# A change to a kernel

A Trainium2 kernel in raw Bass. Each change is traced through the code before it is run; then its result is given, and at the end why.

## The inputs

The reference program's inputs, by name, type and shape:

~~~text
L0_attn_hidden_states: float32 [2, 1024, 1024]
L0_attn_Wqkv: float32 [3072, 1024]
L0_attn_q_ln_w: float32 [1024]
L0_attn_q_ln_b: float32 [1024]
L0_attn_k_ln_w: float32 [1024]
L0_attn_k_ln_b: float32 [1024]
L0_attn_Wout: float32 [1024, 1024]
L0_ffn_weight_real: float32 [1024, 1024]
L0_ffn_bias: float32 [1024]
~~~

## The kernel

This version passes the check below. Parts that the changes do not touch are left out, as marked.

~~~python
from contextlib import ExitStack
import concourse.bass as bass
from concourse import mybir
F32, F16, BF16, U16 = mybir.dt.float32, mybir.dt.float16, mybir.dt.bfloat16, mybir.dt.uint16
ALU = mybir.AluOpType
ACT = mybir.ActivationFunctionType
AX = mybir.AxisListType.X
P = 128
BATCH, SEQ, DM = 2, 1024, 1024
HEADS, DH = 32, 32
TOK = BATCH * SEQ
NT = TOK // P
KT = DM // P
QT = SEQ // P
HALF = 512
LN_EPS = 1e-5
CLIP = 8.0
SX = 256.0
SW = 256.0
GH = 4
NG = HEADS // GH
GROUPS = BATCH * NG
RING = 2
def ready(n, ring=RING):
    return n + 1 + ring
def slot_free(n):
    return n + 1
def stored(j):
    return 16 * j + 16
def tile_loop(eng, step):
    step(0, 0, 0, first=True)
    with eng.Fori(0, NT // 2 - 1) as it:
        step(it * 2 + 1, 1, it)
        step(it * 2 + 2, 0, it + 1)
    step(NT - 1, 1, NT // 2 - 1)
def staggered_loop(eng, step):
    for t in range(2):
        step(t, t, 0, t)
    with eng.Fori(1, NT // 2 - 1) as it:
        for p in range(2):
            step(it * 2 + p, p, it, None)
    for t in range(NT - 2, NT):
        step(t, t % 2, t // 2, t)
def build_program(nc, x, wqkv_t, wout_t, wffn_t, ffn_bias, q_w, q_b, k_w, k_b,
                  ident_h, ident_b, mask_nat, mask_tr, q_fill, k_fill, k_extra, out):
    q_scr = nc.dram_tensor("q_scr", [HEADS, 2 * DH, TOK], F16, kind="Internal").ap()
    k_scr = nc.dram_tensor("k_scr", [HEADS, 2 * DH, TOK], F16, kind="Internal").ap()
    v_scr = nc.dram_tensor("v_scr", [NT, P, HEADS * DH], F32, kind="Internal").ap()
    s_scr = nc.dram_tensor("s_scr", [2 * GROUPS, GH, HALF], F32, kind="Internal").ap()
    r_scr = nc.dram_tensor("r_scr", [2 * GROUPS, GH, HALF], F32, kind="Internal").ap()
    base_scr = nc.dram_tensor("base_scr", [NT, P, DM], F32, kind="Internal").ap()
    ctx = ExitStack()
    with ctx:
        WORDS = 52864
        arena = ctx.enter_context(nc.sbuf_tensor("arena", [P, WORDS], F32))
        small = ctx.enter_context(nc.sbuf_tensor("small", [P, 288], F32))
        def f32(at, n):
            return arena[:, at:at + n]
        def f16(at, n):
            return arena[:, at:at + n // 2].bitcast(F16)
# ... lines 61 to 66 left out
        START = at
# ... lines 68 to 96 left out
        STACKS = 3
# ... lines 98 to 100 left out
        PSLOTS = 4
        PW = GH * HALF
# ... lines 103 to 105 left out
        vg = [f32(at + s * DM, DM).rearrange("p (t j d) -> p t j d", t=QT, j=GH) for s in range(2)]; at += 2 * DM
        os_sb = [f32(at + s * DM, DM).rearrange("p (a q) -> p a q", a=2) for s in range(2)]; at += 2 * DM
        rb = [os_sb[s][:, 1, :] for s in range(2)]
        ot_at = [W1_AT + s * DM for s in range(12)] + [at + s * DM for s in range(2)]
        at += 2 * DM
        assert at <= W0_AT and W1_AT + 12 * DM <= stack_at[0]
        ot_at += [vst_at + s * DM for s in range(2)]
        ot = [f16(a, 2 * SEQ).rearrange("p (s t) -> p s t", s=2) for a in ot_at]
# ... lines 114 to 134 left out
        ps = ctx.enter_context(nc.psum_tensor("ps", [P, 8, HALF], F32))
        def banks(b, n):
            return ps[:, b:b + n, :].rearrange("p b n -> p (b n)")
        def bank16(b):
            return ps[:, b, :].bitcast(F16)
        def sem(name):
            return ctx.enter_context(nc.semaphore(name))
# ... lines 142 to 148 left out
        t_st = [sem(f"t_st{s}") for s in range(2)]
        v_st = [sem(f"v_st{s}") for s in range(2)]
        v_ld = [sem(f"v_ld{s}") for s in range(2)]
        stack_ld = [sem(f"stack_ld{s}") for s in range(STACKS)]
# ... lines 153 to 158 left out
        r_ld = sem("r_ld")
# ... lines 160 to 197 left out
        add_done = sem("add_done")
        pv_done = sem("pv_done")
        o_out = sem("o_out")
        s_out = sem("s_out")
        rec_done = sem("rec_done")
        on_done = sem("on_done")
        oh_done = sem("oh_done")
        ol_done = sem("ol_done")
# ... lines 206 to 210 left out
        F, Q, K, V, WO = range(5)
        LNQ = {Q: "q", K: "k"}
        PIECES = []
        for j in range(GH):
            PIECES += [(j, [(0, 0, P, 0), (1, 0, 2 * P, P)]), (j, [(2, 0, 3 * P, 0)]), (j, [(3, 0, 4 * P, 0)])]
        NA = len(PIECES)
# ... lines 217 to 220 left out
        ROWB, ROWA = 2, NA + 3
        ITEMS = len(PIECES) + 2
        RB = 3
        NATB, TRB, O_BANK, S_BANK = (4, 5, 6), (7, 0, 1), 2, 3
        CHUNKS = [(0, t) for t in range(QT // 2)] + [(1, t) for t in range(QT)]
        NC = len(CHUNKS)
        QB_END = (QT // 2 - 1, NC - 1)
        def span(c):
            qb, t = CHUNKS[c]
            at = max(0, P * t - HALF * qb)
            return qb, t, at, HALF - at
        NATS = [4, 3, 3, 2, 5, 4, 4, 4, 5, 4, 2, 2]
        assert sum(NATS) == ITEMS
        PV_AFTER = {(1, 0): [-2], (2, 0): [-1], (2, 3): [0], (4, 2): [1], (5, 2): [2], (6, 2): [3],
                    (7, 1): [4], (8, 1): [5], (8, 3): [6], (10, 0): [7, 8], (11, 2): [9]}
        def due(c, j):
            return sum(NATS[:c]) + NATS[c] * (j + 1) // GH
        DIRECT = [qb == 0 or t == 0 for qb, t in CHUNKS]
        ADDS = QT - 2
        def adds_for(k):
            n, (qb, t) = k // NC, CHUNKS[k % NC]
            return ADDS * n + (max(1, t - 1) if qb == 1 and t > 0 else 0)
        V_FIRST = NT - 4
        def use(s, pos):
            return ITEMS * s + pos - (1 if s or pos > ROWB else 0)
        def piece_at(pos):
            return PIECES[pos - (pos > ROWB) - (pos > ROWA)]
        def due_in_v(t, k):
            return (ITEMS * ((t - V_FIRST) * (KT - 1) + k + 1)) // ((NT - V_FIRST) * (KT - 1))
        def blk_no(n, qb):
            return 2 * n + qb
        def need(eng, s, v):
            if v > 0:
                eng.wait_ge(s, v)
        SCALE = float(DH) ** -0.5
# ... lines 256 to 268 left out
        def stack_loaded(n):
            return 16 * 7 * (n // STACKS + 1)
        def load_vg(eng, n):
            b, g = n // NG, n % NG
            eng.dma_start(vg[n % 2].rearrange("p t j d -> p t (j d)"),
                          v_scr[b * QT:(b + 1) * QT, :, g * GH * DH:(g + 1) * GH * DH]
                          .rearrange("t p c -> p t c")).then_inc(v_ld[n % 2], 16)
        block = ctx.enter_context(nc.Block())
        @block.sync
        def _(sp):
            def load_x(t, p, j):
                sp.wait_ge(xn_done, slot_free(t))
                sp.dma_start(xc[p], x[bass.ds(t * P, P), :]).then_inc(x_ld[p], 16)
            def load_w(blk, t, p, j):
                sp.wait_ge(w_hi, slot_free(t + NT * (blk - 1)))
                sp.wait_ge(w_lo, slot_free(t + NT * (blk - 1)))
                sp.dma_start(stage[p], w_src[blk][bass.ds(j * P, P), p * HALF:(p + 1) * HALF])\
                  .then_inc(w_ld[p], 16)
            def store_base(t, p):
                sp.wait_ge(mm_out, ready(t))
                sp.dma_start(base_scr[bass.ds(t, 1), :, :].rearrange("o p n -> p (o n)"), fb[p])\
                  .then_inc(base_st[p], 16)
# ... lines 291 to 319 left out
            def store_v(t, p):
                sp.wait_ge(mm_out, ready(t + NT * V))
                sp.dma_start(v_scr[bass.ds(t, 1), :, :].rearrange("o p n -> p (o n)"),
                             vst[p]).then_inc(v_st[p], 16)
            def row_a_in(n):
                sp.wait_ge(nat_out, use(n, ROWA) + 1 + RB)
                sp.dma_start(qs[n % STACKS][P - 1:P, 0], row_a[n % 2][0:16, :]).then_inc(rowa_ld, 16)
            def row_b_in(n):
                sp.wait_ge(nat_out, (use(n + 1, ROWB) if n < GROUPS - 1 else use(GROUPS, 0)) + 1 + RB)
                sp.dma_start(qs[n % STACKS][P - 1:P, 1], row_b[n % 2][0:16, :]).then_inc(rowb_ld, 16)
            def sums_out(m):
                sp.wait_ge(s_out, m + 1)
                sp.dma_start(s_scr[m], os_sb[m % 2][0:P:DH, 1, :]).then_inc(s_st, 16)
                sp.wait_ge(s_st, 16 * (m + 1))
                need(sp, rec_done, m - 1)
                sp.dma_start(rin[m % 2], s_scr[m].rearrange("j (a q) -> (j a) q", q=16)).then_inc(s_ld, 16)
            def recips_in(m):
                sp.wait_ge(rec_done, m + 1)
                sp.dma_start(r_scr[m].rearrange("j (a q) -> (j a) q", q=16), rout[m % 2]).then_inc(r_st, 16)
                sp.wait_ge(r_st, 16 * (m + 1))
                need(sp, on_done, m - 1)
                for j in range(GH):
                    sp.dma_start(rb[m % 2][j * DH:(j + 1) * DH, :], r_scr[m, j].partition_broadcast(DH))\
                      .then_inc(r_ld, 16)
            def load_base(t, p):
                need(sp, c_out, t - 1)
                sp.dma_start(basec[p], base_scr[t]).then_inc(base_ld[p], 16)
                sp.dma_start(xres[p], x[t * P:(t + 1) * P, :]).then_inc(base_ld[p], 16)
            def store_out(t, p):
                sp.wait_ge(c_out, t + 1)
                sp.dma_start(out[t * P:(t + 1) * P, :], outc[p]).then_inc(out_st[p], 16)
            for t in range(2):
                load_w(WO, t, t, 0)
            for s in range(2):
                sp.wait_ge(t_st[s], stored(NT))
            for s in range(STACKS):
                sp.dma_start(qs[s][3 * DH:P].rearrange("p a j t -> p (a j t)"), q_fill).then_inc(fill_ld, 16)
# ... lines 357 to 359 left out
                load_stack(sp, n)
            store_v(0, 0)
            for t in range(2, NT):
                load_w(WO, t, t % 2, t // 2)
                store_v(t - 1, 1 - t % 2)
            row_a_in(0)
            store_v(NT - 1, 1)
            sp.wait_ge(mm_done, NT * 4)
            for n in range(2):
                for s in range(2):
                    sp.wait_ge(v_st[s], stored(QT // 2))
                load_vg(sp, n)
            for n in range(GROUPS):
                row_b_in(n)
                if n > 0:
                    sums_out(blk_no(n - 1, 1))
                    if n == 1:
                        for s in range(2):
                            sp.wait_ge(v_st[s], stored(NT // 2))
                    if n < GROUPS - 1:
                        load_vg(sp, n + 1)
                    if n + 2 < GROUPS:
                        sp.wait_ge(st_done, NC * GH * n)
                        load_stack(sp, n + 2)
                if n < GROUPS - 1:
                    row_a_in(n + 1)
                if n > 0:
                    recips_in(blk_no(n - 1, 1))
                sums_out(blk_no(n, 0))
                recips_in(blk_no(n, 0))
            sp.wait_ge(st_done, NC * GH * (GROUPS - 2))
            for t in range(2):
                load_base(t, t)
            sp.wait_ge(st_done, NC * GH * (GROUPS - 1))
            sp.dma_start(bias, ffn_bias.partition_broadcast(P)).then_inc(bias_ld, 16)
            sums_out(blk_no(GROUPS - 1, 1))
            recips_in(blk_no(GROUPS - 1, 1))
            for t in range(2, NT):
                load_base(t, t % 2)
                store_out(t - 2, t % 2)
            for t in range(NT - 2, NT):
                store_out(t, t % 2)
            for p in range(2):
                sp.wait_ge(out_st[p], 16 * (NT // 2))
        @block.gpsimd
        def _(pool):
            for s in (rstd_done, lo_done):
                pool.sem_inc(s, RING)
            for col, value in ((expo, -0.5), (eps_x, LN_EPS), (eps_qk, LN_EPS * (SX * SW) ** 2),
                               (plus_sx, SX), (minus_sx, -SX)):
                nc.gpsimd.memset(col, value).then_inc(setup, 1)
            pool.wait_ge(setup, 5)
            def variance_plus(g, p, eps):
                pool.wait_ge(stats, ready(g))
                nc.gpsimd.tensor_tensor(var_eps[p], mv[p][:, 1:2], eps, ALU.add).then_inc(ve_done, 1)
                pool.wait_ge(ve_done, g + 1)
            def f_step(t, p):
                variance_plus(t, p, eps_x)
                nc.gpsimd.tensor_tensor(plain[p], var_eps[p], expo, ALU.pow).then_inc(pow_done, 1)
                pool.wait_ge(pow_done, t + 1)
                pool.wait_ge(xn_done, slot_free(t))
                nc.gpsimd.tensor_tensor(minus[p], plain[p], minus_sx, ALU.mult)
                nc.gpsimd.tensor_tensor(rs[p], plain[p], plus_sx, ALU.mult).then_inc(nb_part, 1)
                pool.wait_ge(nb_part, t + 1)
                nc.gpsimd.tensor_tensor(nb[p], mv[p][:, 0:1], minus[p], ALU.mult).then_inc(rstd_done, 1)
            for t in range(2):
                f_step(t, t)
            for j in range(1, KT // 2):
                pool.wait_ge(abs_done, j + 1)
                if j > 1:
                    pool.wait_ge(asump_done, j - 1)
                nc.gpsimd.tensor_tensor(asum[0], wf[0] if j == 1 else asum[0], wf[j], ALU.add)\
                  .then_inc(asump_done, 1)
            with pool.Fori(1, NT // 2) as i:
                for p in range(2):
                    f_step(i * 2 + p, p)
            for blk in (Q, K):
                def qk_step(t, p, j, first=False):
                    g, q = t + NT * blk, t + NT * (blk - 1)
                    variance_plus(g, p, eps_qk)
                    pool.wait_ge(u_done, slot_free(q))
                    nc.gpsimd.tensor_tensor(rs[p], var_eps[p], expo, ALU.pow).then_inc(rstd_done, 1)
                    pool.wait_ge(hi_done, ready(q))
                    nc.gpsimd.tensor_tensor(qhl[p][:, :, 1, :],
                                            u[p].rearrange("p (h d) -> p h d", h=HEADS),
                                            qhl[p][:, :, 0, :], ALU.subtract).then_inc(lo_done, 1)
                tile_loop(pool, qk_step)
            def o_norm(n, qb):
                m = blk_no(n, qb)
                pool.wait_ge(r_ld, 16 * GH * (m + 1))
                o = os_sb[m % 2][:, 0, :]
                nc.gpsimd.tensor_tensor(o, o, rb[m % 2], ALU.mult).then_inc(on_done, 1)
            def o_low(n, qb):
                m = blk_no(n, qb)
                pool.wait_ge(oh_done, m + 1)
                part = [ot[n][:, s, qb * HALF:(qb + 1) * HALF] for s in range(2)]
                nc.gpsimd.tensor_tensor(part[1], os_sb[m % 2][:, 0, :], part[0], ALU.subtract).then_inc(ol_done, 1)
            def add_in(n, c):
                qb, t, at, w = span(c)
                k = n * NC + c
                pool.wait_ge(exp_done, GH * (k + 1))
                if t == 2:
                    need(pool, pv_done, n * NC)
                need(pool, add_done, adds_for(k) - 1)
                former = p32[(k - 1) % PSLOTS] if t == 2 else acc[:, :, at:HALF]
                nc.gpsimd.tensor_tensor(acc[:, :, at:HALF], former, p32[k % PSLOTS][:, :, 0:w], ALU.add)\
                  .then_inc(add_done, 1)
            for n in range(GROUPS):
                for c in range(NC):
                    if not DIRECT[c] and CHUNKS[c][1] > 1:
                        add_in(n, c)
                    if n > 0:
                        if c == 0:
                            o_norm(n - 1, 0)
                        if c == 2:
                            o_low(n - 1, 0)
                        if c == 6:
                            o_norm(n - 1, 1)
                        if c == 9:
                            o_low(n - 1, 1)
            for qb in range(2):
                o_norm(GROUPS - 1, qb)
                o_low(GROUPS - 1, qb)
            pool.wait_ge(bias_ld, 16)
            for t in range(NT):
                p = t % 2
                pool.wait_ge(base_ld[p], 32 * (t // 2 + 1))
                nc.gpsimd.tensor_tensor(basec[p], basec[p], xres[p], ALU.add).then_inc(xres_done, 1)
                pool.wait_ge(xres_done, t + 1)
                nc.gpsimd.tensor_tensor(basec[p], basec[p], bias, ALU.add).then_inc(resid_done, 1)
        @block.scalar
        def _(act):
            for s in (w_hi, xn_done, xh_done, xth_out, hi_done, qt_out):
                act.sem_inc(s, RING)
            for s in (*t_st, *v_st):
                act.sem_inc(s, 16)
            def split_hi(blk, t, p, j):
                act.wait_ge(w_ld[p], j * 16 + (16 * KT * (blk - 1) + 16))
                nc.scalar.activation(wsl[blk % 2][:, bass.ds(j, 1), 0, p * HALF:(p + 1) * HALF]
                                     .rearrange("p o n -> p (o n)"), stage[p], ACT.Copy, scale=SW)\
                  .then_inc(w_hi, 1)
            def xt_high(t, p):
                act.wait_ge(xt_done, ready(t))
                nc.scalar.activation(xnt[:, bass.ds(t, 1), :, 0, :].rearrange("p o k c -> p (o k) c"),
                                     bank16(4 + 2 * p).rearrange("p (k t) -> p k t", k=KT), ACT.Copy)\
                  .then_inc(xth_out, 1)
            def normalize_x(t, p, j):
                act.wait_ge(x_ld[p], j * 16 + 16)
                act.wait_ge(rstd_done, ready(t))
                act.wait_ge(xl_done, slot_free(t))
                nc.scalar.activation(u[p], xc[p], ACT.Identity, bias=nb[p], scale=rs[p])\
                  .then_inc(xn_done, 1)
                act.wait_ge(xn_done, ready(t))
                act.wait_ge(xt_done, slot_free(t))
                nc.scalar.activation(xh[p], u[p], ACT.Copy).then_inc(xh_done, 1)
            for t in range(2):
                normalize_x(t, t, 0)
            for j in range(KT):
                act.wait_ge(wf_ld[j], 16)
                nc.scalar.activation(wsl[F][:, j, 0, :], wf[j], ACT.Sign).then_inc(sign_done, 1)
            xt_high(0, 0)
            act.wait_ge(asump_done, KT // 2 - 1)
            act.wait_ge(asumv_done, KT // 2 - 1)
            for t in range(2):
                split_hi(Q, t, t, 0)
            with act.Fori(1, NT // 2) as j:
                for p in range(2):
                    xt_high(j * 2 + p - 1, 1 - p)
                    split_hi(Q, j * 2 + p, p, j)
                    normalize_x(j * 2 + p, p, j)
            xt_high(NT - 1, 1)
            def turn_out(scr, q, t, p, stores):
                act.wait_ge(qt_done, ready(q))
                act.wait_ge(t_st[p], stored(stores))
                half = HEADS // 4
                for c in range(2):
                    ins = nc.scalar.activation(
                        tbuf[p][:, c * half:(c + 1) * half, :],
                        bank16(4 + 2 * p + c).rearrange("p (j t) -> p j t", t=P), ACT.Copy)
                ins.then_inc(qt_out, 1)
                act.wait_ge(qt_out, ready(q))
                dst = scr.rearrange("h r t -> (h r) t").rearrange("(j p) t -> p j t", p=P)
                act.dma_start(dst[:, :, bass.ds(t * P, P)], tbuf[p]).then_inc(t_st[p], 16)
            for s in range(2):
                act.wait_ge(base_st[s], stored(NT // 2))
            for blk in (Q, K):
                act.wait_ge(mm_done, NT * blk)
                def qk_step(t, p, j, first=False):
                    q = t + NT * (blk - 1)
                    split_hi(blk + 1, t, p, j)
                    if not first:
                        before = (j if p else j - 1) + NT // 2 * (blk - 1)
                        turn_out({Q: q_scr, K: k_scr}[blk], q - 1, t - 1, 1 - p, before)
                    elif blk == K:
                        turn_out(q_scr, NT - 1, NT - 1, 1, NT // 2 - 1)
                    act.wait_ge(u_done, ready(q))
                    act.wait_ge(qt_done, slot_free(q))
                    nc.scalar.activation(qhl[p][:, :, 0, :],
                                         u[p].rearrange("p (h d) -> p h d", h=HEADS),
                                         ACT.Copy).then_inc(hi_done, 1)
                tile_loop(act, qk_step)
            act.wait_ge(mm_done, NT * V)
            for t in range(NT):
                p, j = t % 2, t // 2
                split_hi(WO, t, p, j)
                if t == 0:
                    turn_out(k_scr, 2 * NT - 1, NT - 1, 1, NT - 1)
            def exps(n, c, j):
                k = n * NC + c
                x = GH * k + j
                w = span(c)[3]
                if j == 0:
                    need(act, pv_done, k - PSLOTS + 1)
                    need(act, add_done, adds_for(k - PSLOTS))
                act.wait_ge(st_done, x + 1)
                nc.scalar.activation(p32[k % PSLOTS][:, j, 0:w], ps[:, TRB[x % RB], 0:w],
                                     ACT.Exp, scale=SCALE).then_inc(exp_done, 1)
            def os_copy(n, qb):
                m = blk_no(n, qb)
                act.wait_ge(pv_done, n * NC + QB_END[qb] + 1)
                need(act, ol_done, m - 1)
                nc.scalar.activation(os_sb[m % 2][:, 0, :], ps[:, O_BANK, :], ACT.Copy).then_inc(o_out, 1)
                nc.scalar.activation(os_sb[m % 2][:, 1, :], ps[:, S_BANK, :], ACT.Copy).then_inc(s_out, 1)
            def o_high(n, qb):
                m = blk_no(n, qb)
                act.wait_ge(on_done, m + 1)
                nc.scalar.activation(ot[n][:, 0, qb * HALF:(qb + 1) * HALF], os_sb[m % 2][:, 0, :], ACT.Copy)\
                  .then_inc(oh_done, 1)
            act.wait_ge(mm_done, NT * 4)
            act.wait_ge(w_lo, ready(NT * 4 - 1))
            for s in range(2):
                act.wait_ge(v_st[s], stored(NT // 2))
            for n in range(GROUPS):
                for c in range(NC):
                    for j in range(GH):
                        exps(n, c, j)
                        if n > 0:
                            if (c, j) == (0, 3):
                                o_high(n - 1, 0)
                            if (c, j) == (2, 0):
                                os_copy(n - 1, 1)
                            if (c, j) == (8, 1):
                                o_high(n - 1, 1)
                        if (c, j) == (6, 2):
                            os_copy(n, 0)
            o_high(GROUPS - 1, 0)
            os_copy(GROUPS - 1, 1)
            o_high(GROUPS - 1, 1)
        @block.vector
        def _(dve):
            for s in (w_lo, stats, xl_done, xtl_out, mm_out, u_done):
                dve.sem_inc(s, RING)
            dve.sem_inc(nat_out, RB)
            for s in base_st:
                dve.sem_inc(s, 16)
            nc.vector.memset(ones_w, SW).then_inc(ones_v, 1)
            nc.vector.memset(ones, 1.0).then_inc(ones_set, 1)
            def split_lo(blk, t, p, j):
                dve.wait_ge(w_hi, ready(t + NT * (blk - 1)))
                part = [wsl[blk % 2][:, bass.ds(j, 1), s, p * HALF:(p + 1) * HALF]
                        .rearrange("p o n -> p (o n)") for s in range(2)]
                nc.vector.scalar_tensor_tensor(part[1], stage[p], SW, part[0], ALU.mult, ALU.subtract)\
                  .then_inc(w_lo, 1)
            def statistics(g, p, between):
                for c in range(2):
                    ins = nc.vector.bn_stats(bst[p][:, 6 * c:6 * c + 6], xc[p][:, c * HALF:(c + 1) * HALF])
                ins.then_inc(bn_part, 1)
                dve.wait_ge(bn_part, g + 1)
                dve.wait_ge(rstd_done, slot_free(g))
                between()
                nc.vector.bn_aggr(mv[p], bst[p]).then_inc(stats, 1)
            def f_out(t, p, j):
                dve.wait_ge(mm_done, t + 1)
                dve.wait_ge(base_st[p], stored(j))
                nc.vector.tensor_tensor(fb[p], banks(2 * p, 2), alpha, ALU.mult).then_inc(mm_out, 1)
            def xt_low(t, p):
                dve.wait_ge(xt_done, ready(t))
                nc.vector.tensor_copy(xnt[:, bass.ds(t, 1), :, 1, :].rearrange("p o k c -> p (o k) c"),
                                      bank16(5 + 2 * p).rearrange("p (k t) -> p k t", k=KT))\
                  .then_inc(xtl_out, 1)
            def x_low(t, p):
                dve.wait_ge(xh_done, ready(t))
                nc.vector.tensor_tensor(xl[p], u[p], xh[p], ALU.subtract).then_inc(xl_done, 1)
            def f_step(t, p, j, last=False):
                xt_low(t - 1, 1 - p)
                if last:
                    split_lo(Q, t, p, j)
                else:
                    dve.wait_ge(x_ld[1 - p], (j + p) * 16 + 16)
                    statistics(t + 1, 1 - p, lambda: split_lo(Q, t, p, j))
                x_low(t, p)
                f_out(t - 2, p, j - 1)
            for t in range(2):
                dve.wait_ge(x_ld[t], 16)
                statistics(t, t, lambda: None)
            for t in range(2):
                x_low(t, t)
            xt_low(0, 0)
            for j in range(KT):
                dve.wait_ge(sign_done, j + 1)
                nc.vector.scalar_tensor_tensor(wf[j], wf[j], -1.0, wf[j], ALU.mult, ALU.max)\
                  .then_inc(abs_done, 1)
                if j == KT // 2:
                    dve.wait_ge(x_ld[0], 32)
                    statistics(2, 0, lambda: None)
            for j in range(KT // 2 + 1, KT):
                dve.wait_ge(abs_done, j + 1)
                if j > KT // 2 + 1:
                    dve.wait_ge(asumv_done, j - KT // 2 - 1)
                nc.vector.tensor_tensor(asum[1], wf[KT // 2] if j == KT // 2 + 1 else asum[1], wf[j],
                                        ALU.add).then_inc(asumv_done, 1)
            for t in range(2):
                split_lo(Q, t, t, 0)
            dve.wait_ge(alpha_sum, 1)
            nc.vector.tensor_scalar(alpha, banks(2, 2), 1.0 / (DM * SX), None, ALU.mult)\
              .then_inc(alpha_set, 1)
            dve.wait_ge(alpha_set, 1)
            with dve.Fori(1, NT // 2 - 1) as j:
                for p in range(2):
                    f_step(j * 2 + p, p, j)
            f_step(NT - 2, 0, NT // 2 - 1)
            f_step(NT - 1, 1, NT // 2 - 1, last=True)
            xt_low(NT - 1, 1)
            for p in range(2):
                f_out(NT - 2 + p, p, NT // 2 - 1)
            def clipped(g, p, dst):
                dve.wait_ge(mm_done, g + 1)
                lim = CLIP * SX * SW
                nc.vector.tensor_scalar(dst[p], banks(2 * p, 2), lim, -lim, ALU.min, ALU.max)\
                  .then_inc(mm_out, 1)
            dve.wait_ge(xn_done, ready(NT - 1))
            dve.wait_ge(bc_ld, 16 * 4)
            for blk in (Q, K):
                def qk_step(t, p, j, first=False):
                    g, q = t + NT * blk, t + NT * (blk - 1)
                    w, b = ln_w[LNQ[blk]], ln_b[LNQ[blk]]
                    clipped(g, p, xc)
                    dve.wait_ge(mm_out, ready(g))
                    statistics(g, p, lambda: split_lo(blk + 1, t, p, j))
                    dve.wait_ge(rstd_done, ready(g))
                    dve.wait_ge(lo_done, slot_free(q))
                    nc.vector.scalar_tensor_tensor(u[p], xc[p], mv[p][:, 0:1], w, ALU.subtract, ALU.mult)\
                      .then_inc(uw_done, 1)
                    dve.wait_ge(uw_done, q + 1)
                    nc.vector.scalar_tensor_tensor(u[p], u[p], rs[p], b, ALU.mult, ALU.add)\
                      .then_inc(u_done, 1)
                tile_loop(dve, qk_step)
            def maxima(s, pos):
                j, parts = piece_at(pos)
                dve.wait_ge(nat_done, use(s, pos) + 1)
                for i, key, width, col in parts:
                    at = j * 4 + (i if i < 4 else 16 + i - 4 if key == 0 else 32 + i - 4)
                    ins = nc.vector.tensor_reduce(negm[s % 2][:, at:at + 1],
                                                  ps[:, NATB[use(s, pos) % RB], col:col + width],
                                                  AX, ALU.max, negate=True)
                ins.then_inc(nat_out, 1)
            def both_halves(n):
                dve.wait_ge(nat_out, use(n, ITEMS - 1) + 1 + RB)
                nc.vector.tensor_tensor(negm[n % 2][:, 16:32], negm[n % 2][:, 16:32], negm[n % 2][:, 32:48],
                                        ALU.min).then_inc(negm_done, 1)
            def row_out(n, at, row, loads):
                dve.wait_ge(nat_done, at + 1)
                need(dve, loads, 16 * (n - 1))
                nc.vector.tensor_copy(row[n % 2][0:16, :], bank16(NATB[at % RB])[0:16, 0:P]).then_inc(nat_out, 1)
            def nat_item(s, pos):
                if pos == ROWB:
                    if s > 0:
                        row_out(s - 1, use(s, ROWB), row_b, rowb_ld)
                elif pos == ROWA:
                    row_out(s, use(s, ROWA), row_a, rowa_ld)
                else:
                    maxima(s, pos)
                    if pos == ITEMS - 1:
                        both_halves(s)
            for t in range(NT):
                p, j = t % 2, t // 2
                if t >= V_FIRST:
                    for pos in range(due_in_v(t, -1), due_in_v(t, KT - 2)):
                        nat_item(0, pos)
                dve.wait_ge(v_st[p], stored(j))
                clipped(t + NT * V, p, vst)
                split_lo(WO, t, p, j)
            def recips(n, qb):
                m = blk_no(n, qb)
                dve.wait_ge(s_ld, 16 * (m + 1))
                need(dve, r_st, 16 * (m - 1))
                nc.vector.reciprocal(rout[m % 2], rin[m % 2]).then_inc(rec_done, 1)
            dve.wait_ge(v_st[1], stored(NT // 2))
            for n in range(GROUPS):
                for pos in range(ITEMS):
                    if n < GROUPS - 1:
                        nat_item(n + 1, pos)
                    elif pos == 0:
                        row_out(n, use(GROUPS, 0), row_b, rowb_ld)
                    if pos == 16 and n > 0:
                        recips(n - 1, 1)
                    if pos == 31:
                        recips(n, 0)
            def c_out_step(t, p):
                dve.wait_ge(c_done, t + 1)
                dve.wait_ge(resid_done, t + 1)
                need(dve, out_st[p], 16 * (t // 2))
                nc.vector.scalar_tensor_tensor(outc[p], banks(4 + 2 * p, 2), 1.0 / (SX * SW), basec[p],
                                               ALU.mult, ALU.add).then_inc(c_out, 1)
            recips(GROUPS - 1, 1)
            c_out_step(0, 0)
            for t in range(1, NT):
                c_out_step(t, t % 2)
        @block.tensor
        def _(pe):
            for s in (xt_done, qt_done):
                pe.sem_inc(s, RING)
            pe.wait_ge(const_ld, 16 * 4)
            def turn_x(t, p):
                pe.wait_ge(xl_done, ready(t))
                pe.wait_ge(xth_out, slot_free(t))
                pe.wait_ge(xtl_out, slot_free(t))
                for c, part in enumerate((xh[p], xl[p])):
                    for k in range(KT):
                        ins = nc.tensor.transpose(bank16(4 + 2 * p + c)[:, k * P:(k + 1) * P],
                                                  part[:, k * P:(k + 1) * P], idh)
                ins.then_inc(xt_done, 1)
            def product(dst, lhs, wparts, passes, between=None):
                order = [(a, b) for a in range(2) for b in range(2) if (a, b) in passes]
                for k in range(KT):
                    for a, b in order:
                        for c in range(2):
                            ins = nc.tensor.matmul(dst[c], lhs(k, a),
                                                   wparts[:, k, b, c * HALF:(c + 1) * HALF],
                                                   start=(k == 0 and (a, b) == order[0]),
                                                   stop=(k == KT - 1 and (a, b) == order[-1]))
                    if between and k < KT - 1:
                        between(k)
                return ins
            THREE = ((0, 0), (0, 1), (1, 0))
            TWO = ((0, 0), (1, 0))
            def block_product(blk, t, p, between=None):
                pe.wait_ge(mm_out, slot_free(t + NT * blk))
                product([ps[:, 2 * p + c, :] for c in range(2)],
                        lambda k, a: xnt[:, bass.ds(t, 1), k, a, :].rearrange("p o c -> p (o c)"),
                        wsl[blk % 2], TWO if blk == F else THREE, between).then_inc(mm_done, 1)
            def f_product(t, p):
                pe.wait_ge(xth_out, ready(t))
                pe.wait_ge(xtl_out, ready(t))
                block_product(F, t, p)
            for t in range(2):
                turn_x(t, t)
            pe.wait_ge(sign_done, KT)
            f_product(0, 0)
            pe.wait_ge(ones_set, 1)
            pe.wait_ge(asump_done, KT // 2 - 1)
            pe.wait_ge(asumv_done, KT // 2 - 1)
            for c in range(2):
                for s in range(2):
                    ins = nc.tensor.matmul(ps[:, 2 + c, :], ones, asum[s][:, c * HALF:(c + 1) * HALF],
                                           start=(s == 0), stop=(s == 1))
            ins.then_inc(alpha_sum, 1)
            turn_x(2, 0)
            pe.wait_ge(alpha_set, 1)
            f_product(1, 1)
            with pe.Fori(1, NT // 2 - 1) as j:
                for p in range(2):
                    turn_x(j * 2 + p + 1, 1 - p)
                    f_product(j * 2 + p, p)
            turn_x(NT - 1, 1)
            f_product(NT - 2, 0)
            f_product(NT - 1, 1)
            def turn_qk(q, p):
                pe.wait_ge(lo_done, ready(q))
                pe.wait_ge(qt_out, slot_free(q))
                for m in range(HEADS // 2):
                    src = qhl[p][:, 2 * m:2 * m + 2, :, :].rearrange("p h s d -> p (h s d)")
                    ins = nc.tensor.transpose(bank16(4 + 2 * p + m // 8)[:, (m % 8) * P:(m % 8 + 1) * P],
                                              src, idh)
                ins.then_inc(qt_done, 1)
            for blk in (Q, K):
                pe.wait_ge(w_lo, ready(NT * blk - 1))
                def step(t, p, j, first=False):
                    block_product(blk, t, p)
                    if blk == K or not first:
                        turn_qk(t + (NT * (blk - 1) - 1), 1 - p)
                tile_loop(pe, step)
            def maxima(s, pos):
                j, parts = piece_at(pos)
                q, k = qs[s % STACKS], ks[s % STACKS]
                pe.wait_ge(nat_out, use(s, pos) + 1)
                for i, key, width, col in parts:
                    dst = ps[:, NATB[use(s, pos) % RB], col:col + width]
                    diagonal = key + width == P * (i + 1)
                    ins = nc.tensor.matmul(dst, q[0:P - 1, i // 4, j, i % 4 * P:(i % 4 + 1) * P], k[0:P - 1, j, key:key + width],
                                           start=True, stop=not diagonal)
                    if diagonal:
                        ins = nc.tensor.matmul(dst[:, width - P:width], idb, mnat, start=False, stop=True)
                ins.then_inc(nat_done, 1)
            def row(src, at):
                pe.wait_ge(nat_out, at + 1)
                nc.tensor.transpose(bank16(NATB[at % RB])[0:16, 0:P], src, idh).then_inc(nat_done, 1)
            def row_a_turn(n):
                pe.wait_ge(nat_out, use(n, NA) + 1 + RB)
                row(negm[n % 2][:, 0:16], use(n, ROWA))
            def row_b_turn(n, at):
                pe.wait_ge(negm_done, n + 1)
                row(negm[n % 2][:, 16:32], at)
            def nat_item(s, pos):
                if pos == ROWB:
                    if s > 0:
                        row_b_turn(s - 1, use(s, ROWB))
                elif pos == ROWA:
                    row_a_turn(s)
                else:
                    if pos == 0:
                        pe.wait_ge(stack_ld[s % STACKS], stack_loaded(s))
                    maxima(s, pos)
# ... lines 873 to 884 left out
                def between(k):
                    for pos in range(due_in_v(t, k - 1), due_in_v(t, k)):
                        nat_item(0, pos)
                block_product(V, t, t % 2, between)
            def scores(n, c, j):
                x = (n * NC + c) * GH + j
                qb, t, at, w = span(c)
                q, k = qs[n % STACKS], ks[n % STACKS]
                q0 = qb * HALF + at
                need(pe, exp_done, x - RB + 1)
                dst = ps[:, TRB[x % RB], 0:w]
                diagonal = q0 == P * t
                ins = nc.tensor.matmul(dst, k[:, j, t * P:(t + 1) * P], q[:, qb, j, at:at + w],
# ... lines 898 to 901 left out
            def with_v(k):
                n, c = k // NC, k % NC
                qb, t, at, w = span(c)
                first, last = t == 0, c == QB_END[qb]
                p, v = p32[k % PSLOTS], vg[n % 2]
                pe.wait_ge(exp_done, GH * (k + 1))
                if first:
                    need(pe, o_out, blk_no(n, qb))
                if c == 0:
                    pe.wait_ge(v_ld[n % 2], 16 * (n // 2 + 1))
                def dst(bank, j, at):
                    return ps[j * DH:(j + 1) * DH, bank, at:HALF]
                for j in range(GH):
                    ins = nc.tensor.matmul(dst(O_BANK, j, at), v[:, t, j, :], p[:, j, 0:w], start=first, stop=last)
                if first:
                    need(pe, s_out, blk_no(n, qb))
                if DIRECT[c]:
                    for j in range(GH):
                        ins = nc.tensor.matmul(dst(S_BANK, j, at), ones_w, p[:, j, 0:w],
                                               start=first, stop=last and qb == 0)
                if last and qb == 1:
                    pe.wait_ge(add_done, ADDS * (n + 1))
                    for j in range(GH):
                        ins = nc.tensor.matmul(dst(S_BANK, j, 0), ones_w, acc[:, j, :], start=False, stop=True)
                ins.then_inc(pv_done, 1)
            pe.wait_ge(mm_out, ready(NT * 4 - 1))
            pe.wait_ge(ones_v, 1)
            for n in range(GROUPS):
                pe.wait_ge(rowa_ld, 16 * (n + 1))
                for c in range(NC):
                    if c == QB_END[0] + 1:
                        pe.wait_ge(rowb_ld, 16 * (n + 1))
                    for j in range(GH):
                        scores(n, c, j)
                        if n < GROUPS - 1:
                            for pos in range(due(c, j - 1), due(c, j)):
                                nat_item(n + 1, pos)
                        elif (c, j) == (0, 0):
                            row_b_turn(n, use(GROUPS, 0))
                        for late in PV_AFTER.get((c, j), []):
                            if n > 0 or late >= 0:
                                with_v(n * NC + late)
            def out_product(t):
                need(pe, c_out, t - 1)
                i, b = t % QT, t // QT
                if i == 0:
                    pe.wait_ge(ol_done, 2 * NG * (b + 1))
                product([ps[:, 4 + 2 * (t % 2) + c, :] for c in range(2)],
                        lambda k, a: ot[b * NG + k][:, a, i * P:(i + 1) * P],
                        wo, THREE).then_inc(c_done, 1)
            pe.wait_ge(nat_out, use(GROUPS, 0) + 1 + RB)
            out_product(0)
            for k in range(GROUPS * NC - 2, GROUPS * NC):
                with_v(k)
            pe.wait_ge(exp_done, GROUPS * NC * GH)
            for t in range(1, NT):
                out_product(t)
_INS = ["L0_attn_hidden_states", "L0_attn_Wqkv", "L0_attn_Wout", "L0_ffn_weight_real", "L0_ffn_bias",
# ... lines 960 to 975 left out
    def bf(v):
        return (v.astype(np.float32).view(np.uint32) >> 16).astype(np.uint16)
    return {"ident_h": eye.astype(np.float16), "ident_b": bf(eye), "mask_nat": bf(nat),
            "mask_tr": bf(nat.T.copy()), "q_fill": q_fill, "k_fill": k_fill, "k_extra": k_extra}
def kernel(**inputs):
# ... lines 981 to 996 left out
    args = [nc.dram_tensor(f"in_{n}", v.shape, mybir.dt.from_np(v.dtype), kind="ExternalInput").ap()
            for n, v in arrays.items()]
    out = nc.dram_tensor("out_dram", (TOK, DM), F32, kind="ExternalOutput").ap()
# ... lines 1000 to 1003 left out
~~~

## The check

Each version is built for the chip and then run in the instruction-level simulator with its race detector on. The run must end, and the outputs must be finite and agree with the reference within bounds. A version can fail by a data race, a semaphore race, a deadlock, NaN or inf, wrong values, a read of memory that it has not written, or a refusal by the build. The simulator fills memory that was never written with NaN and refuses most reads of bytes that still belong to an earlier tile.

## Change 1, to the kernel above

~~~diff
--- before.py
+++ after.py
@@ -574,12 +574,11 @@
                 act.wait_ge(st_done, x + 1)
                 nc.scalar.activation(p32[k % PSLOTS][:, j, 0:w], ps[:, TRB[x % RB], 0:w],
                                      ACT.Exp, scale=SCALE).then_inc(exp_done, 1)
-            def os_copy(n, qb):
+            def o_copy(n, qb):
                 m = blk_no(n, qb)
                 act.wait_ge(pv_done, n * NC + QB_END[qb] + 1)
                 need(act, ol_done, m - 1)
                 nc.scalar.activation(os_sb[m % 2][:, 0, :], ps[:, O_BANK, :], ACT.Copy).then_inc(o_out, 1)
-                nc.scalar.activation(os_sb[m % 2][:, 1, :], ps[:, S_BANK, :], ACT.Copy).then_inc(s_out, 1)
             def o_high(n, qb):
                 m = blk_no(n, qb)
                 act.wait_ge(on_done, m + 1)
@@ -597,13 +596,13 @@
                             if (c, j) == (0, 3):
                                 o_high(n - 1, 0)
                             if (c, j) == (2, 0):
-                                os_copy(n - 1, 1)
+                                o_copy(n - 1, 1)
                             if (c, j) == (8, 1):
                                 o_high(n - 1, 1)
                         if (c, j) == (6, 2):
-                            os_copy(n, 0)
+                            o_copy(n, 0)
             o_high(GROUPS - 1, 0)
-            os_copy(GROUPS - 1, 1)
+            o_copy(GROUPS - 1, 1)
             o_high(GROUPS - 1, 1)
         @block.vector
         def _(dve):
@@ -744,6 +743,11 @@
                 dve.wait_ge(s_ld, 16 * (m + 1))
                 need(dve, r_st, 16 * (m - 1))
                 nc.vector.reciprocal(rout[m % 2], rin[m % 2]).then_inc(rec_done, 1)
+            def s_copy(n, qb):
+                m = blk_no(n, qb)
+                dve.wait_ge(pv_done, n * NC + QB_END[qb] + 1)
+                need(dve, on_done, m - 1)
+                nc.vector.tensor_copy(os_sb[m % 2][:, 1, :], ps[:, S_BANK, :]).then_inc(s_out, 1)
             dve.wait_ge(v_st[1], stored(NT // 2))
             for n in range(GROUPS):
                 for pos in range(ITEMS):
@@ -751,6 +755,10 @@
                         nat_item(n + 1, pos)
                     elif pos == 0:
                         row_out(n, use(GROUPS, 0), row_b, rowb_ld)
+                    if pos == due(2, 0) and n > 0:
+                        s_copy(n - 1, 1)
+                    if pos == due(6, 2):
+                        s_copy(n, 0)
                     if pos == 16 and n > 0:
                         recips(n - 1, 1)
                     if pos == 31:
@@ -761,6 +769,7 @@
                 need(dve, out_st[p], 16 * (t // 2))
                 nc.vector.scalar_tensor_tensor(outc[p], banks(4 + 2 * p, 2), 1.0 / (SX * SW), basec[p],
                                                ALU.mult, ALU.add).then_inc(c_out, 1)
+            s_copy(GROUPS - 1, 1)
             recips(GROUPS - 1, 1)
             c_out_step(0, 0)
             for t in range(1, NT):
~~~

### Trace

1. The hunks in order.
- Hunk 1: `os_copy` becomes `o_copy` on ScalarE. The copy of `S_BANK` (bank 3) into `os_sb[m % 2][:, 1, :]`, with `then_inc(s_out, 1)`, is removed.
- Hunk 2: the three call sites are renamed: (2,0), (6,2) and the tail.
- Hunk 3: a new `s_copy` on VectorE waits on `pv_done` and `on_done`, copies bank 3 to the same SBUF row and increments `s_out`.
- Hunk 4: `s_copy(n - 1, 1)` at `pos == due(2, 0)`, and `s_copy(n, 0)` at `pos == due(6, 2)`.
- Hunk 5: `s_copy(GROUPS - 1, 1)` before the last `recips`.

2. Constants. GROUPS = 2 * 8 = 16. CHUNKS holds 4 + 8, so NC = 12 and `QB_END` = (3, 11). NATS sums to 42 = ITEMS. `due(2, 0)` = 4 + 3 + 3*1//4 = 7. `due(6, 2)` = 21 + 4*3//4 = 24. Blocks m run from 0 to 31.

3. Operand legality. `nc.vector.tensor_copy(os_sb[m % 2][:, 1, :], ps[:, S_BANK, :])` is fp32, one PSUM input of 512 columns, with SBUF output. The Trainium skill's PSUM page lets VectorE read PSUM, and its write-dtype rule is not touched because the output is SBUF.

4. Bank 3 order. Could VectorE read bank 3 while TensorE writes it? The read waits for `pv_done` >= n*12 + QB_END + 1, the last product of the block. The next write of bank 3 sits behind `need(pe, s_out, blk_no(n, qb))`. For m = 0, `s_out` must reach 1 before block 1; for m = 15, 16 before block 16. Bank 2 is read by ScalarE under `o_out`. TensorE may write bank 2 while VectorE reads bank 3, but those are different banks. There is no collision.

5. Does VectorE get stuck at pos 7? On TensorE in group n > 0, (2,0) issues no nat item (`due(2, -1)` = 7, `due(2, 0)` = 7), then `with_v(12n - 1)`. Item 7 is issued at (2,1), so by the time VectorE has finished item 7 the product it wants is already issued. `with_v(12n)` at (2,3) needs `s_out` >= 2n. Before it TensorE issues items 7, 8 and 9, and item 9 only needs the bank of item 6. VectorE reaches item 7, copies and increments `s_out`. No cycle.

6. At pos 24: `due(6, 1)` = 23, so (6,2) issues item 23 and then `with_v(12n + 3)`, which gives `pv_done` = 12n + 4. Item 24 comes at (6,3). `with_v(12n + 4)` at (7,1) needs `s_out` >= 2n + 1 and stands behind items 24 to 26. Item 26 needs only item 23 evacuated. VectorE can reach the copy. In group 15 no nat items gate these positions, and `row_out` at pos 0 has its transpose issued at (0,0).

7. The wait on `on_done`. `need(dve, on_done, m - 1)` means that `o_norm` of block m - 2 has completed, which was the last reader of `rb[m % 2]`, the same bytes as row 1. For m = 2n it wants `o_norm(n - 1, 0)`, called by GpSimd at c == 0 of group n, fed by `recips(n - 1, 0)` at pos 31 of the previous group. For m = 2n - 1 it wants `o_norm(n - 2, 1)`, called at c == 6 of group n - 1. Both are available without this copy. The earlier DMA read of row 1 in `sums_out(m - 2)` precedes through `s_st`, `s_ld`, `rec_done`, `r_st` and `r_ld`. Row 1 is ordered.

8. Reciprocals. `recips(n - 1, 1)` at pos 16 needs `s_ld` of m = 2n - 1, which needs `s_out` = 2n from pos 7. `recips(n, 0)` at pos 31 needs the copy from pos 24. On SP, `recips_in(2n - 1)` comes before `sums_out(2n)`, and its `rec_done` comes from pos 16. Order is kept. At the tail, `s_copy(15, 1)` precedes `recips(15, 1)`.

9. What did the removed ScalarE copy also order? `o_norm` reads and writes row 0: `o = os_sb[m % 2][:, 0, :]`, and its only wait is `pool.wait_ge(r_ld, 16 * GH * (m + 1))`. Formerly `r_ld` led back through `rec_done` and `s_ld` to an `s_out` raised by ScalarE behind its row 0 copy; the skill calls the ScalarE queue strict FIFO. Now `s_out` comes from VectorE, which waits on `pv_done` and `on_done` but never on `o_out`. Does another path cover row 0?

10. Even blocks, m = 2n. `o_norm(n, 0)` follows `add_in(n, 11)`, which waits `exp_done` >= 4*(12n + 12). The exps of chunk 11 needed `pv_done` >= 12n + 8. That many products include `with_v(12n + 4)`, which waited `o_out` >= 2n + 1. Row 0 is ordered, also for m = 30.

11. Odd blocks below 31, m = 2n - 1. `o_norm(n - 1, 1)` runs at c == 6 after `add_in(n, 6)`: chunk 6 is (1, 2), not DIRECT, t > 1. That waits for exps which needed `pv_done` >= 12n + 3, behind `with_v(12n)` and its `need(pe, o_out, 2n)`. Ordered.

12. The last block, m = 31. ScalarE tail: `o_high(15, 0)`, `o_copy(15, 1)`, `o_high(15, 1)`. GpSimd tail: `o_norm(15, 0)`, `o_low(15, 0)`, `o_norm(15, 1)`. The GpSimd waits before the last are `oh_done` >= 31, raised by `o_high(15, 0)`, which ScalarE runs before `o_copy(15, 1)`, and `r_ld` >= 2048. The latter leads to `r_st`, `rec_done` = 32, `s_ld`, `s_out` = 32, `s_copy(15, 1)`, and from there to `pv_done` >= 192 and `on_done` >= 30. No later product waits for `o_out` = 32, since `need(pe, o_out, ...)` last asks for 31. No exp follows either. The SP waits in between (`st_done`, `s_st`, `r_st`, `on_done`) do not come from that copy.

13. So the ScalarE write of `os_sb[1][:, 0, :]` for m = 31 and the GpSimd read and write of it in `o_norm(15, 1)` have no order between them. The DMA round trips make the copy likely to land first, so values may well be right, but delay is not a semaphore.

14. Tail liveness. `c_out_step(0, 0)` needs `resid_done`, raised by GpSimd after block 31. That needs `recips(15, 1)`, which VectorE issues earlier. `out_product(0)` and `out_product(1)` need no `c_out`. The run ends. Output products use banks 4 to 7, away from bank 3.

15. Weighing. Bank 3, row 1, the counts and liveness all close. One fault remains, present on every schedule because no wait chain exists: row 0 of the final block between ScalarE and GpSimd. With the race detector on, a data race is the expected first report.

Verdict before the run: it fails with a data race (chance of passing: 6 in 100).

### Result

The version failed with a data race.

~~~text
RaceCondition: Single-core race (core 0)
READ(arena) without proper synchronization with prior op WRITE(arena) which is Activation instruction #1079, but this READ is only synchronized with Activation instructions through #1078.
Prior Instruction I-4133 : ACT Activation wait:S[ol_done]>=30 out=[dt.float32@arena_set+13696:[[52864, 128], [1, 512]]] in=[dt.float32@ps_set+1024:[[4096, 128], [1, 512]], 0, 1, 0] func=ActivationFunctionType.Copy  update:S[o_out]++1
Current Instruction I-1633 :  PL TensorTensor wait:S[r_ld]>=2048 out=[dt.float32@arena_set+13696:[[52864, 128], [1, 512]]] in=[dt.float32@arena_set+13696:[[52864, 128], [1, 512]], dt.float32@arena_set+14208:[[52864, 128], [1, 512]]] op=AluOpType.mult  update:S[on_done]++1
~~~

## Trying a fix

Steps 12 and 13 found this fault. I-4133 is `o_copy(15, 1)` with `ol_done` >= 30; I-1633 is `o_norm(15, 1)` with `r_ld` >= 2048. Both touch row 0 of `os_sb[1]` at 13696. `o_norm` can itself wait for `o_out` of its block.

~~~diff
--- before.py
+++ after.py
@@ -447,4 +447,5 @@
             def o_norm(n, qb):
                 m = blk_no(n, qb)
+                pool.wait_ge(o_out, m + 1)
                 pool.wait_ge(r_ld, 16 * GH * (m + 1))
                 o = os_sb[m % 2][:, 0, :]
~~~

The wait for `o_out` >= m + 1 puts every `o_norm` behind its own block's ScalarE copy, and for m = 31 it asks for 32, the full count. No cycle appears: `o_copy(15, 1)` waits only for `pv_done` and `ol_done` >= 30, both supplied before the last `o_norm`. Earlier blocks already had the order. What remains is a second race hidden behind the first, perhaps on row 1 or bank 3, which the trace found ordered. Chance of passing: 90 in 100.

The patched version passed the check.

The patched version passed, so the detector now finds `o_norm` ordered after `o_copy`, and the added wait closes no deadlock; it was not run on a chip. The patch cures the fault. For the blocks below 31 the wait repeats an order that steps 10 and 11 had found. It keeps the whole change and gives up no legitimate overlap, since `o_norm` needs its own block's copy in any case.

## Why change 1 failed

Engines are ordered only by semaphores: so says the Trainium skill's architecture overview, and the message applies it. Before the change one ScalarE queue raised `s_out` after its row 0 copy, so the chain to `r_ld` carried that copy too.

A chip has the same gap: a late copy would let GpSimd scale stale bytes, or would overwrite the product. The DMA round trips make that timing unlikely (not run).

The trace in hindsight. The forecast of a data race was right. Steps 9 and 12 decided it: the first saw that `s_out` no longer carries the ScalarE copy, the second that nothing waits for `o_out` = 32. Both hold, as do steps 10 and 11, with `pv_done` at least 12n + 8 and 12n + 3 behind the exps. The first run confirms step 13. It stopped at that race and did not test bank 3, row 1 or liveness (steps 4 to 8 and 14) to the end; the patched version ran through them and passed.

To carry over. When one of two back-to-back copies moves to another engine, list each consumer that learned of the remaining copy only through the moved copy's semaphore. Check the last block separately, where the later iterations' waits that covered it no longer exist.
